# A change to a kernel

A Trainium2 kernel in raw Bass. Each change is traced through the code before it is run; then its result is given, and at the end why.

## The inputs

The reference program's inputs, by name, type and shape:

~~~text
L0_attn_a_hidden_states: float32 [16, 1024, 256]
L0_attn_a_w_qkv: float32 [768, 256]
L0_attn_a_b_qkv: float32 [768]
L0_attn_b_Wq: float32 [256, 256]
L0_attn_b_Wk: float32 [256, 256]
L0_attn_b_Wv: float32 [256, 256]
L0_attn_b_Wo: float32 [256, 256]
L0_attn_b_lambda_q1: float32 [8]
L0_attn_b_lambda_k1: float32 [8]
L0_attn_b_lambda_q2: float32 [8]
L0_attn_b_lambda_k2: float32 [8]
L0_attn_b_subln_g: float32 [16]
L0_ffn_cn_w1: float32 [256, 256]
L0_ffn_cn_b1: float32 [256]
L0_ffn_cn_w2: float32 [256, 128]
L0_ffn_cn_b2: float32 [128]
L0_ffn_cn_w3: float32 [128, 64]
L0_ffn_cn_b3: float32 [64]
L0_ffn_cn_w4: float32 [64, 1]
L0_ffn_cn_b4: float32 [1]
L0_ffn_gc_w1: float32 [256, 128]
L0_ffn_gc_b1: float32 [128]
L0_ffn_gc_w2: float32 [128, 64]
L0_ffn_gc_b2: float32 [64]
L0_ffn_gc_w3: float32 [64, 1]
L0_ffn_gc_b3: float32 [1]
L0_ffn_adaptive_range: float32 [1]
~~~

## The kernel

This version passes the check below. Parts that the changes do not touch are left out, as marked.

~~~python
from contextlib import ExitStack
import concourse.bass as bass
from concourse import mybir
F32 = mybir.dt.float32
BF16 = mybir.dt.bfloat16
ALU = mybir.AluOpType
ACT = mybir.ActivationFunctionType
AX = mybir.AxisListType
P = 128
N, D = 1024, 256
T = N // P
C = D // P
HALF = 512
NB = N // HALF
EPS = 1e-5
LB = 32
LH = 16
LD = D // LH
LC = LH // C
RB = N // LD
DH = 32
DD = 8
DP = DD // 2
VH = DH // 2
VW = 32
G = 4
PS = 3
NG = DH // G
# ... lines 29 to 35 left out
PB = 2
TT = PB * T
CH = PB * NB
LAMBDA_INIT = 0.8 - 0.6 * 2.718281828459045 ** (-0.3 * 12)
def build(nc, a, out, scratch, rows):
    B = a["x"].shape[0]
    PAIRS = B // PB
    with ExitStack() as ctx:
# ... lines 44 to 46 left out
        def sem(name):
            s = ctx.enter_context(nc.semaphore(name))
            sems.append(s)
            return s
        ps = ctx.enter_context(nc.psum_tensor("ps", [P, 8, HALF], F32))
        x = sb("x", [P, TT, D])
        hh = sb("hh", [P, 8 * N])
# ... lines 54 to 84 left out
        hmask = sb("hmask", [P, LC])
        sign = sb("sign", [P, C])
        st = sb("st", [P, TT, 6])
        mv = sb("mv", [P, TT, 2])
        rstd = sb("rstd", [P, TT])
        nhalf = sb("nhalf", [P, TT])
# ... lines 91 to 93 left out
        k7 = sb("k7", [P, 1])
# ... lines 95 to 97 left out
        work = sb("work", [P, 17408])
# ... lines 99 to 105 left out
        xin = vbuf[:, 4 * N:8 * N].rearrange("p (t d) -> p t d", t=TT)
# ... lines 107 to 112 left out
        s_c = sem("s_c")
# ... lines 114 to 129 left out
            def _(sp):
                sp.dma_start(xin[:, :, :], tokens(a["x"], 0, 0, TT)).then_inc(s_x0, 16)
                for dst, src in loads:
                    full = tuple(slice(None) for _ in src.shape)
                    sp.dma_start(dst[full], src).then_inc(s_w, 16)
                sp.wait_ge(s_w, 16 * len(loads))
                sp.wait_ge(s_x0, 16)
            @block.gpsimd
            def _(pool):
                pool.memset(nhalf[:, :], -0.5).then_inc(s_c, 1)
                pool.memset(none[:, :], -1.0).then_inc(s_c, 1)
                pool.wait_ge(s_c, 2)
# ... lines 142 to 145 left out
                def link(ins):
                    done[0] += 1
                    ins.then_inc(s_v0, 1)
                    v.wait_ge(s_v0, done[0])
# ... lines 150 to 167 left out
            def _(act):
                act.wait_ge(s_v0, 16)
                act.activation(lt[:, 2:4], lt[:, 0:2], ACT.Exp).then_inc(s_lam, 1)
        s_v1 = sem("s_v1")
        with nc.Block() as block:
            @block.vector
            def _(v):
                v.wait_ge(s_lam, 1)
                v.tensor_tensor(lt[:, 4:5], lt[:, 3:4], lt[:, 2:3], ALU.subtract).then_inc(s_v1, 1)
                v.wait_ge(s_v1, 1)
                v.tensor_scalar(nlam[:, :], lt[:, 4:5], -LAMBDA_INIT, None, ALU.add).then_inc(s_v1, 1)
# ... lines 179 to 191 stand in the diff
                    def normalised(n):
                        for t in range(4 * n, 4 * n + 4):
                            v.tensor_scalar(h[:, t, :], x[:, t, :], mv[:, t, 0:1], rstd[:, t:t + 1],
                                            ALU.subtract, ALU.mult).then_inc(s_h, 1)
                    def keep(n):
# ... lines 197 to 216 stand in the diff
                        pe.wait_ge(s_h, t + 1)
                        for c in range(C):
                            at = (t % 4) * P
                            mm = pe.transpose(ps[:, 4 * (t // T) + c * NB + t % T // 4, at:at + P],
                                              h[:, t, c * P:(c + 1) * P], ident[:, :])
                        mm.then_inc(s_tp, 1)
                @block.scalar
                def _(act):
                    for n in range(CH):
# ... lines 226 to 238 stand in the diff
            mx, zs, rz = (work[:, o + i * TT * LH:o + (i + 1) * TT * LH].rearrange("p (t h) -> p t h", t=TT)
                          for i in range(3))
            s_qk = sem("la_qk")
            s_qke = sem("la_qke")
            s_val = sem("la_val")
            s_z = sem("la_z")
            s_vz = sem("la_vz")
# ... lines 246 to 252 stand in the diff
            BLK = P // LB
            REGROUP = T + 3
            def qk_bank(b, k):
                return KV[k] * NB if b == 0 else VB + 2 * (k % 2)
            with nc.Block() as block:
                @block.tensor
                def _(pe):
# ... lines 260 to 271 left out
                    def v_piece(b, r):
                        pe.wait_ge(s_qke, (len(KV) + 3 if b else 1) + r // 2)
                        for t in (2 * r, 2 * r + 1):
                            for c in range(C):
                                mm = pe.matmul(ps[:, VB + r, (t % 2) * D:(t % 2 + 1) * D],
                                               hT[:, b, c, t * P:(t + 1) * P],
                                               w_qkv[:, c, 2 * D:3 * D], start=c == 0, stop=c == C - 1)
                        mm.then_inc(s_val, 1)
                    def scores(t):
                        b, tb = t // T, t % T
                        if tb == 0:
# ... lines 283 to 302 stand in the diff
                            for e in range(2):
# ... lines 304 to 310 stand in the diff
                    def regroup(b, k):
                        if k == 0:
                            pe.wait_ge(s_x, T * (b + 1))
                        if b == 0:
                            pe.wait_ge(s_vz, VR + k + 1)
# ... lines 316 to 326 left out
                    for r in range(VR):
                        v_piece(0, r)
                    for t in range(TT + 2):
                        if t < TT:
                            scores(t)
                        if t >= 2:
# ... lines 333 to 372 stand in the diff
                        return ps[:, t % 2, :].rearrange("p (h n) -> p h n", h=LH)
                    def maximum(t):
                        v.wait_ge(s_sc, C * (t + 1))
                        v.tensor_reduce(mx[:, t, :], scores_of(t), AX.X, ALU.max).then_inc(s_mx, 1)
                    def shift(t):
                        v.wait_ge(s_mx, t + 1)
# ... lines 379 to 392 left out
                    def residual(b, k):
                        c, i0 = k // 2, (k % 2) * 8
                        v.wait_ge(s_rg, 4 * b + k + 1)
                        xv, xi = (y[:, T * b + 4 * c:T * b + 4 * c + 4, i0 * LD:(i0 + 8) * LD]
                                  .rearrange("p h (i d) -> p h i d", d=LD) for y in (x, xin))
                        v.tensor_tensor(xv, xi, ps[:, VB + k, :].rearrange("p (i h d) -> p h i d", i=8, d=LD),
                                        ALU.add).then_inc(s_xs, 1)
# ... lines 400 to 406 stand in the diff
                        if t >= 1:
                            total(t - 1)
                        if t < TT:
                            maximum(t)
                        if t >= 1:
                            inverse(t - 1)
                        if t < TT:
# ... lines 414 to 423 stand in the diff
                def _(act):
                    def qk_keep(b, k):
                        m = KV[k]
                        act.wait_ge(s_qk, len(KV) * b + k + 1)
                        src = ps[:, qk_bank(b, k):qk_bank(b, k) + NB, :].rearrange("p b n -> p (b n)")
                        act.activation(qkT[:, b, m, :], src, ACT.Identity, bias=b_qk[:, m:m + 1]).then_inc(s_qke, 1)
                    def exponentials(t):
                        act.wait_ge(s_sd, t + 1)
                        if t >= 2:
                            act.wait_ge(s_pa, BLK * (t - 1))
                        act.activation(pr[t % 2], sd[t % 2], ACT.Exp, scale=LD ** -0.5).then_inc(s_pr, 1)
                    def place(t):
                        act.wait_ge(s_tr, t + 1)
# ... lines 437 to 443 stand in the diff
                    def keep(t):
                        b, tb = t // T, t % T
                        act.wait_ge(s_o, t + 1)
                        act.copy(hT[:, b, :, tb * P:(tb + 1) * P],
                                 ps[:, 2 + t % 2, 0:D].rearrange("p (c n) -> p c n", c=C)).then_inc(s_x, 1)
                    for k in range(len(KV)):
                        qk_keep(0, k)
                    for t in range(TT + 3):
                        if t < TT:
                            exponentials(t)
                        if 1 <= t <= TT:
                            place(t - 1)
                        if t >= 3:
# ... lines 457 to 467 stand in the diff
            tmp = [hT[:, chunk_of(n)[0], :, chunk_of(n)[1]] for n in range(CH)]
            sm = work[:, 16 * N:17 * N]
            gm = sm[:, 0:2 * PB].rearrange("p (c b) -> p c b", c=C)
            ga, gb, gt, gk, base = sm[:, 4:6], sm[0:64, 6:8], sm[:, 8:10], sm[:, 10:12], sm[:, 12:14]
# ... lines 472 to 475 left out
            s_l1, s_eu, s_ev = sem(f"{tag}_l1"), sem(f"{tag}_eu"), sem(f"{tag}_ev")
            s_gm, s_g, s_ga, s_bs = sem(f"{tag}_gm"), sem(f"{tag}_g"), sem(f"{tag}_ga"), sem(f"{tag}_bs")
            s_a1, s_l2, s_a2 = sem(f"{tag}_a1"), sem(f"{tag}_l2"), sem(f"{tag}_a2")
            s_l3, s_a3, s_l4, s_th = sem(f"{tag}_l3"), sem(f"{tag}_a3"), sem(f"{tag}_l4"), sem(f"{tag}_th")
            s_cr, s_rw = sem(f"{tag}_cr"), sem(f"{tag}_rw")
# ... lines 481 to 489 stand in the diff
                    def global_net(layer):
                        if layer == 0:
                            pe.wait_ge(s_gm, PB)
                            for c in range(C):
                                mm = pe.matmul(ps[:, 7, 0:2], g1[:, c, :], gm[:, c, :], start=c == 0,
                                               stop=c == C - 1)
                            mm.then_inc(s_g, 1)
                        elif layer == 1:
                            pe.wait_ge(s_ga, 1)
                            pe.matmul(ps[0:64, 7, 2:4], g2[:, :], ga, start=True, stop=True).then_inc(s_g, 1)
                        else:
                            pe.wait_ge(s_ga, 2)
                            pe.matmul(ps[:, 7, 4:6], g3r[:, :], gb, start=True, stop=True).then_inc(s_g, 1)
                    def layer1(n):
# ... lines 504 to 533 stand in the diff
                            for t in range(4):
# ... lines 535 to 553 stand in the diff
                        act.wait_ge(s_g, 1)
                        act.activation(ga, ps[:, 7, 0:2], ACT.Gelu, bias=c1[:, 0:1], scale=1.0 / N).then_inc(s_ga, 1)
                        act.wait_ge(s_g, 2)
                        act.activation(gb, ps[0:64, 7, 2:4], ACT.Gelu, bias=c2[:, 0:1]).then_inc(s_ga, 1)
                        act.wait_ge(s_g, 3)
# ... lines 559 to 582 stand in the diff
                    def last(group):
                        for n in group:
# ... lines 585 to 615 stand in the diff
                    def link(ins):
                        done[0] += 1
                        ins.then_inc(s_v, 1)
                        v.wait_ge(s_v, done[0])
# ... lines 620 to 633 stand in the diff
                        ck1, ck2, ck3 = (ck[:, b, i, :] for i in range(CYCLES))
                        v.wait_ge(s_ck[b], 16 * (CYCLES - 1))
                        link(v.tensor_tensor(f1[b], ck1, ck2, ALU.mult))
                        link(v.tensor_scalar(f2[b], f1[b], -1.0, 1.0, ALU.mult, ALU.add))
                        link(v.tensor_tensor(f3[b], ck1, ck2, ALU.add))
                        v.wait_ge(s_tz, NB * (b + 1))
# ... lines 640 to 647 left out
                        v.wait_ge(s_f, b + 1)
                    def blocks(y, t):
                        return y[:, t, :].rearrange("p (k q) -> p k q", k=4)
                    def add_twisted(b, t):
                        tt = T * b + t
                        hk, xk = blocks(h, tt), blocks(x, tt)
                        v.scalar_tensor_tensor(out=xk[:, 0:4:3, :], in0=hk[:, 2:0:-1, :], scalar=f7[b][:, t:t + 1],
# ... lines 655 to 721 stand in the diff
                            sp.dma_start(ck[:, b, i, :], rows[i, b, :].rearrange("(t p) -> p t", p=P),
# ... lines 723 to 730 stand in the diff
                    for b in range(PB):
                        sp.wait_ge(s_ck[b], 16 * (CYCLES - 1))
        def diff_project():
            UNITS = PB * 2
            room = [[work[:, (6 * i + k) * N:(6 * i + k + 1) * N] for k in range(6)] for i in range(2)]
# ... lines 736 to 841 left out
        s_tp, s_rz, s_nm, s_at, s_sq = (sem(f"do_{n}") for n in ("tp", "rz", "nm", "at", "sq"))
# ... lines 843 to 908 left out
        def diff_attention(project_pe, project_values, project_dve, project_pool, project_act, project_sp,
# ... lines 910 to 928 left out
            EB, OB = (4, 5, 6), 7
# ... lines 930 to 960 left out
            with nc.Block() as block:
# ... lines 962 to 1066 left out
                def _(v):
                    def reduce(m):
                        g, t, i, r = max_tile(m)
                        b = max_bank(m)
                        if m % STEPS == 0 and g >= 2:
                            v.wait_ge(s_mc, CUTS * (g - 1))
                        v.wait_ge(s_ms, NB * (m + 1))
                        v.tensor_reduce(mfull[:, g % 2, r // ROWS, i * T + t:i * T + t + 1],
                                        ps[:, b:b + NB, :].rearrange("p b n -> p (b n)"), AX.X,
                                        ALU.max).then_inc(s_mr, 1)
                    project_dve(v)
                    for m in range(LAST):
                        reduce(m)
                    for step in (combine, mean_square, normalise):
                        for j in range(2):
                            step(v, j)
# ... lines 1083 to 1086 left out
                        def link(ins):
                            done[0] += 1
                            ins.then_inc(s_mc, 1)
                            pool.wait_ge(s_mc, done[0])
# ... lines 1091 to 1100 left out
                        def link(ins):
                            done[0] += 1
                            ins.then_inc(s_ch, 1)
                            pool.wait_ge(s_ch, done[0])
# ... lines 1105 to 1128 left out
                def _(act):
# ... lines 1130 to 1154 left out
                    for e in CLOCK:
                        if e in EARLY:
                            keep_raw(EARLY.index(e))
                        if 0 <= e < LAST:
                            for n in range(NB):
                                exponentials(NB * e + n)
                        if at(e, TURN) is not None:
# ... lines 1162 to 1168 stand in the diff
                def _(pe):
                    def features(t):
                        if t == T:
# ... lines 1172 to 1193 left out
                @block.vector
                def _(v):
                    def residual(t):
                        v.wait_ge(s_wm, t + 1)
# ... lines 1198 to 1204 stand in the diff
                    for t in range(TT + 1):
                        if t < TT:
# ... lines 1207 to 1212 stand in the diff
                def _(pool):
# ... lines 1214 to 1219 stand in the diff
                        act.wait_ge(s_wt, t + 1)
# ... lines 1221 to 1235 stand in the diff
            nc.all_engine_barrier()
def rope_tables():
    import numpy as np
# ... lines 1239 to 1242 left out
def kernel(**inputs):
# ... lines 1244 to 1256 left out
    A, Bb, F = "L0_attn_a_", "L0_attn_b_", "L0_ffn_"
# ... lines 1258 to 1286 left out
    aps, ins = {}, {}
    for name, v in arrays.items():
        v = np.ascontiguousarray(v)
        ins["in_" + name] = v
        aps[name] = nc.dram_tensor("in_" + name, v.shape, mybir.dt.from_np(v.dtype), kind="ExternalInput").ap()
    shape = arrays["x"].shape
    out = nc.dram_tensor("out_0", shape, F32, kind="ExternalOutput").ap()
    scratch = nc.dram_tensor("scratch", (PB, 2, PARTS, 2, P, N), BF16, kind="Internal").ap()
# ... lines 1295 to 1298 left out
~~~

## The check

Each version is built for the chip and then run in the instruction-level simulator with its race detector on. The run must end, and the outputs must be finite and agree with the reference within bounds. A version can fail by a data race, a semaphore race, a deadlock, NaN or inf, wrong values, a read of memory that it has not written, or a refusal by the build. The simulator fills memory that was never written with NaN and refuses most reads of bytes that still belong to an earlier tile. The race detector takes semaphore waits and drains, with what follows from them, as order. Queue order serves between TensorE's matmuls and transposes, except in the row-tile case below; on another engine it does not order a compute instruction's write after an earlier compute instruction's read, whatever the distance. It also counts as data races, when nothing orders them, two engines on one PSUM bank and 32-partition quadrant, reads included; two matmuls from different row tiles of one tiling mode into one bank and quadrant; and two Pool instructions in which different Q7 cores both read or both write the same 16 partitions, the cores being counted from each operand's start partition. A wait on an engine's compute instruction covers its earlier compute instructions. Most reads of SBUF or PSUM bytes last written under another tensor's name are refused, padding included.

## Change 1, to the kernel above

~~~diff
--- before.py
+++ after.py
@@ -179,13 +179,35 @@
                 for t in range(TT):
                     v.bn_stats(st[:, t, :], xin[:, t, :]).then_inc(s_v1, 1)
                 v.wait_ge(s_v1, 2 + TT)
+                for t in range(TT):
+                    v.bn_aggr(mv[:, t, :], st[:, t, :]).then_inc(s_v1, 1)
+                v.wait_ge(s_v1, 2 + 2 * TT)
+                v.tensor_scalar(rstd[:, :], mv[:, :, 1], EPS, None, ALU.add).then_inc(s_v1, 1)
+            @block.gpsimd
+            def _(pool):
+                pool.wait_ge(s_v1, 3 + 2 * TT)
+                pool.tensor_tensor(rstd[:, :], rstd[:, :], nhalf[:, :], ALU.pow).then_inc(s_c, 1)
+                pool.wait_ge(s_c, 3)
             @block.sync
             def _(sp):
                 for r in (0, ROWS):
                     sp.dma_start(kop[r + KQ:r + KM, :, :, :], a["minus"]).then_inc(s_w, 16)
                 sp.wait_ge(s_w, 16 * (len(loads) + 2))
-        def layernorm(tag, x=x):
-            s_mv, s_rs, s_h, s_tp = (sem(f"{tag}_{n}") for n in ("mv", "rs", "h", "tp"))
+        def spread(v, norm, b):
+            s_mv, s_var, s_rs = norm
+            sequence = slice(T * b, T * (b + 1))
+            v.wait_ge(s_mv, T * (2 * b + 1))
+            for t in range(T * b, T * (b + 1)):
+                v.bn_aggr(mv[:, t, :], st[:, t, :]).then_inc(s_mv, 1)
+            v.wait_ge(s_mv, 2 * T * (b + 1))
+            v.tensor_scalar(rstd[:, sequence], mv[:, sequence, 1], EPS, None, ALU.add).then_inc(s_var, 1)
+        def root(pool, norm, b):
+            s_mv, s_var, s_rs = norm
+            sequence = slice(T * b, T * (b + 1))
+            pool.wait_ge(s_var, b + 1)
+            pool.tensor_tensor(rstd[:, sequence], rstd[:, sequence], nhalf[:, sequence], ALU.pow).then_inc(s_rs, 1)
+        def layernorm(tag, norm=None, x=x):
+            s_h, s_tp = (sem(f"{tag}_{n}") for n in ("h", "tp"))
             with nc.Block() as block:
                 @block.vector
                 def _(v):
@@ -197,20 +219,19 @@
                         b, cols = chunk_of(n)
                         v.wait_ge(s_tp, 4 * (n + 1))
                         v.tensor_copy(hT[:, b, 1, cols], ps[:, 4 * b + NB + n % NB, :])
-                    for t in range(TT):
-                        v.bn_aggr(mv[:, t, :], st[:, t, :]).then_inc(s_mv, 1)
-                    v.wait_ge(s_mv, TT)
-                    v.tensor_scalar(rstd[:, :], mv[:, :, 1], EPS, None, ALU.add).then_inc(s_rs, 1)
-                    v.wait_ge(s_rs, 2)
+                    if norm:
+                        spread(v, norm, 1)
                     for n in range(CH + 1):
                         if n < CH:
+                            if norm and n % NB == 0:
+                                v.wait_ge(norm[2], n // NB + 1)
                             normalised(n)
                         if n >= 1:
                             keep(n - 1)
-                @block.gpsimd
-                def _(pool):
-                    pool.wait_ge(s_rs, 1)
-                    pool.tensor_tensor(rstd[:, :], rstd[:, :], nhalf[:, 0:TT], ALU.pow).then_inc(s_rs, 1)
+                if norm:
+                    @block.gpsimd
+                    def _(pool):
+                        root(pool, norm, 1)
                 @block.tensor
                 def _(pe):
                     for t in range(TT):
@@ -226,13 +247,16 @@
                         b, cols = chunk_of(n)
                         act.wait_ge(s_tp, 4 * (n + 1))
                         act.copy(hT[:, b, 0, cols], ps[:, 4 * b + n % NB, :])
-        def local_attention():
+        def local_attention(norm):
             qkT = work[:, 0:8 * N].rearrange("p (b m n) -> p b m n", b=PB, m=4)
-            zeroed = work[:, 8 * N:16 * N].rearrange("p (b k) -> p b k", b=PB)
-            vz = work[:, 8 * N:16 * N].rearrange("p (b t h w) -> p b t h w", b=PB, t=T, w=2 * LD)
-            vze = work[:, 8 * N:16 * N].rearrange("p (t j e s d) -> p t j e s d", t=TT, e=2, s=2, d=LD)
+            padded = work[:, 8 * N:12 * N]
+            vz = padded.rearrange("p (t h w) -> p t h w", t=T, w=2 * LD)
+            vze = padded.rearrange("p (t j e s d) -> p t j e s d", t=T, e=2, s=2, d=LD)
             PT = [low[:, 2 * N * i:2 * N * (i + 1)].rearrange("p (h n) -> p h n", h=LH) for i in range(2)]
-            kx = [hh[:, i * N:(i + 1) * N].rearrange("p (h n) -> p h n", h=LC) for i in range(4)]
+            cleared = [hh[:, 0:4 * N], work[:, 12 * N:16 * N]]
+            kx = [y.rearrange("p (c h n) -> p c h n", c=C, h=LC) for y in cleared]
+            PAIR = 2 * P
+            KXS = 16 * C * LC
             sd = [qf[:, i * HALF:(i + 1) * HALF].rearrange("p (h n) -> p h n", h=LH) for i in range(2)]
             pr = [qf[:, (2 + i) * HALF:(3 + i) * HALF].rearrange("p (h n) -> p h n", h=LH) for i in range(2)]
             o = 16 * N
@@ -246,7 +270,8 @@
             VB = 4
             KV = (2, 3, 0, 1)
             VR = T // 2
-            s_kx, s_sc, s_mx, s_sd = sem("la_kx"), sem("la_sc"), sem("la_mx"), sem("la_sd")
+            s_kx = [sem(f"la_kx{i}") for i in range(2)]
+            s_sc, s_mx, s_sd = sem("la_sc"), sem("la_mx"), sem("la_sd")
             s_pr, s_zs, s_rz, s_nm = sem("la_pr"), sem("la_zs"), sem("la_rz"), sem("la_nm")
             s_tr, s_pa, s_o, s_x = sem("la_tr"), sem("la_pa"), sem("la_o"), sem("la_x")
             s_rg, s_xs = sem("la_rg"), sem("la_xs")
@@ -283,20 +308,22 @@
                             pe.wait_ge(s_qke, len(KV) * (b + 1))
                         if t >= 2:
                             pe.wait_ge(s_sd, t - 1)
+                        pe.wait_ge(s_kx[t // 2 % 2], KXS * (t // 4 + 1))
                         for c in range(C):
-                            pe.wait_ge(s_kx, C * t + c + 1)
                             for k in range(BLK):
                                 r = slice(k * LB, (k + 1) * LB)
                                 mm = pe.matmul(ps[r, t % 2, c * 256:(c + 1) * 256],
                                                qkT[:, b, c, tb * P + k * LB:tb * P + (k + 1) * LB],
-                                               kx[(C * t + c) % len(kx)][:, :, r],
+                                               kx[t // 2 % 2][:, c, :, t % 2 * P + k * LB:t % 2 * P + (k + 1) * LB],
                                                start=True, stop=True)
                             mm.then_inc(s_sc, 1)
                     def values(t):
                         b, tb = t // T, t % T
                         pe.wait_ge(s_pa, BLK * (t + 1))
-                        if tb == 0:
-                            pe.wait_ge(s_vz, VR * (b + 1))
+                        if b == 0 and tb == 0:
+                            pe.wait_ge(s_vz, VR)
+                        if b and tb % 2 == 0:
+                            pe.wait_ge(s_vz, VR + tb // 2 + 1)
                         if t >= 2:
                             pe.wait_ge(s_x, t - 1)
                         for c in range(C):
@@ -304,7 +331,7 @@
                                 for j in range(4):
                                     i = LC * c + 2 * j + e
                                     mm = pe.matmul(ps[32 * j:32 * (j + 1), 2 + t % 2, c * P:(c + 1) * P],
-                                                   vz[:, b, tb, i, :], PT[t % 2][:, i, :], start=e == 0, stop=e == 1,
+                                                   vz[:, tb, i, :], PT[t % 2][:, i, :], start=e == 0, stop=e == 1,
                                                    skip_group_check=True)
                         mm.then_inc(s_o, 1)
                     pick = ident[:, :].rearrange("p (h e d) -> p e h d", e=2, d=LD)
@@ -333,40 +360,48 @@
                             values(t - 2)
                         if t < 4:
                             qk_piece(1, t)
-                        elif t < 8:
-                            v_piece(1, t - 4)
+                        elif t < 4 + 2 * VR and t % 2 == 0:
+                            v_piece(1, t // 2 - 2)
                         if REGROUP <= t < REGROUP + 4:
                             regroup(0, t - REGROUP)
                     for k in range(4):
                         regroup(1, k)
                 @block.gpsimd
                 def _(pool):
-                    for b in range(PB):
-                        pool.memset(zeroed[:, b, :], 0.0).then_inc(s_z, 1)
+                    pool.memset(cleared[0], 0.0).then_inc(s_z, 1)
+                    pool.memset(padded, 0.0).then_inc(s_z, 1)
+                    pool.memset(cleared[1], 0.0).then_inc(s_z, 1)
                     for i in range(2):
                         pool.memset(PT[i], 0.0).then_inc(s_z, 1)
-                    for t in range(TT):
-                        b, tb = t // T, t % T
-                        if tb == 0:
-                            pool.wait_ge(s_qke, len(KV) * b + 2)
+                    root(pool, norm, 0)
+                @block.sync
+                def _(sp):
+                    for j in range(TT // 2):
+                        b, at = j // (T // 2), j % (T // 2) * PAIR
+                        if j % (T // 2) == 0:
+                            sp.wait_ge(s_qke, len(KV) * b + 2)
+                        if j < 2:
+                            sp.wait_ge(s_z, (1, 3)[j])
+                        else:
+                            sp.wait_ge(s_sc, 2 * C * (j - 1))
                         for c in range(C):
-                            i = C * t + c
-                            if i >= len(kx):
-                                pool.wait_ge(s_sc, i - len(kx) + 1)
-                            pool.tensor_tensor(kx[i % len(kx)],
-                                               qkT[:, b, 2 + c, tb * P:(tb + 1) * P][:, None, :].to_broadcast([P, LC, P]),
-                                               hmask[:, :, None].to_broadcast([P, LC, P]), ALU.mult).then_inc(s_kx, 1)
+                            for i in range(LC):
+                                r = slice(LD * i, LD * (i + 1))
+                                sp.dma_start(kx[j % 2][r, c, i, :],
+                                             qkT[r, b, 2 + c, at:at + PAIR]).then_inc(s_kx[j % 2], 16)
                 @block.vector
                 def _(v):
                     bias = b_v[:, :].rearrange("p (j e d) -> p j e d", e=2, d=LD)
                     def v_keep(b, r):
-                        if r == 0:
-                            v.wait_ge(s_z, b + 1)
+                        if b == 0 and r == 0:
+                            v.wait_ge(s_z, 2)
+                        if b:
+                            v.wait_ge(s_o, 2 * r + 2)
                         v.wait_ge(s_val, VR * b + r + 1)
                         src = ps[:, VB + r, :].rearrange("p (t j e d) -> p t j e d", t=2, e=2, d=LD)
                         for i in range(2):
                             for e in range(2):
-                                ins = v.tensor_tensor(vze[:, T * b + 2 * r + i, :, e, e, :], src[:, i, :, e, :],
+                                ins = v.tensor_tensor(vze[:, 2 * r + i, :, e, e, :], src[:, i, :, e, :],
                                                       bias[:, :, e, :], ALU.add)
                         ins.then_inc(s_vz, 1)
                     def scores_of(t):
@@ -400,7 +435,7 @@
                         if k % 2:
                             v.wait_ge(s_xs, 4 * b + k + 1)
                             for t in range(T * b + 4 * c, T * b + 4 * c + 4):
-                                v.bn_stats(st[:, t, :], x[:, t, :])
+                                v.bn_stats(st[:, t, :], x[:, t, :]).then_inc(norm[0], 1)
                     for r in range(VR):
                         v_keep(0, r)
                     for t in range(TT + 1):
@@ -414,10 +449,12 @@
                             shift(t)
                         if t >= 1:
                             turn(t - 1)
-                        if 5 <= t < 9:
-                            v_keep(1, t - 5)
+                        if 5 <= t < 5 + 2 * VR and t % 2:
+                            v_keep(1, (t - 5) // 2)
                         if REGROUP < t <= REGROUP + 4:
                             residual(0, t - REGROUP - 1)
+                        if t == REGROUP + 4:
+                            spread(v, norm, 0)
                     for k in range(4):
                         residual(1, k)
                 @block.scalar
@@ -437,7 +474,7 @@
                         if t >= 2:
                             act.wait_ge(s_o, t - 1)
                         else:
-                            act.wait_ge(s_z, PB + t + 1)
+                            act.wait_ge(s_z, t + 4)
                         for k in range(BLK):
                             r = slice(k * LB, (k + 1) * LB)
                             act.copy(PT[t % 2][r, :, r], pr[t % 2][r]).then_inc(s_pa, 1)
@@ -457,11 +494,10 @@
                             keep(t - 3)
                         if t < 4:
                             qk_keep(1, t)
-        def ffn(tag, q=None):
+        def ffn(tag, norm, q=None):
             CYCLES = 3
             U, V, pre, a1 = ([work[:, (4 * i + n) * N:(4 * i + n + 1) * N].rearrange("p (m k) -> p m k", m=C)
                               for n in range(CH)] for i in range(4))
-            ah = work[:, 0:4 * N].rearrange("p (t d) -> p t d", t=TT)
             a2 = [qf[:, half(n)] for n in range(CH)]
             a3 = [qf[0:64, half(n)] for n in range(CH)]
             cr = [[low[:, half(CH * i + n)] for n in range(CH)] for i in range(CYCLES - 1)]
@@ -481,9 +517,16 @@
             s_ck = [sem(f"{tag}_ck{b}") for b in range(PB)]
             s_col, s_tz = sem(f"{tag}_col"), sem(f"{tag}_tz")
             s_tm, s_pre, s_q, s_y = sem(f"{tag}_tm"), sem(f"{tag}_pre"), sem(f"{tag}_q"), sem(f"{tag}_y")
-            s_v, s_p, s_ah, s_f = (sem(f"{tag}_{n}") for n in ("v", "p", "ah", "f"))
-            s_xt, s_xo, s_in, s_out = (sem(f"{tag}_{n}") for n in ("xt", "xo", "in", "out"))
-            GROUPS = ((0, 1), (2, 3))
+            s_v, s_p, s_f = (sem(f"{tag}_{n}") for n in ("v", "p", "f"))
+            s_xo, s_in, s_out = (sem(f"{tag}_{n}") for n in ("xo", "in", "out"))
+            A, Z = (0, 1), (2, 3)
+            ORDER = [(i, n) for i, group in ((0, A), (1, A), (0, Z), (2, A), (1, Z), (2, Z)) for n in group]
+            COUPLED = [(i, n) for i, n in ORDER if i < CYCLES - 1]
+            OPENED = [(0, 0), (0, 1), (0, 2), (1, 0), (1, 1), (0, 3), (2, 0), (2, 1), (1, 2), (1, 3), (2, 2), (2, 3)]
+            def nth(order, i, n):
+                return order.index((i, n)) + 1
+            def first_bank(n):
+                return 0 if n == 0 else 4
             with nc.Block() as block:
                 @block.tensor
                 def _(pe):
@@ -504,30 +547,28 @@
                         b, cols = chunk_of(n)
                         for k, w in enumerate((w1, w1t)):
                             if n >= 2:
-                                pe.wait_ge((s_eu, s_ev)[k], C * (n - 1))
+                                pe.wait_ge((s_eu, s_ev)[k], C * n)
                             for m in range(C):
-                                if n == CH - 1 and k == 1 and m == C - 1:
+                                if n == 1 and k == 1 and m == C - 1:
                                     pe.wait_ge(s_ga, 3)
                                 for c in range(C):
-                                    mm = pe.matmul(ps[:, 4 * (n % 2) + 2 * k + m, :], w[:, c, m * P:(m + 1) * P],
+                                    mm = pe.matmul(ps[:, first_bank(n) + 2 * k + m, :], w[:, c, m * P:(m + 1) * P],
                                                    hT[:, b, c, cols], start=c == 0, stop=c == C - 1)
                                 mm.then_inc(s_l1, 1)
-                                if n == CH - 1 and C * k + m < 3:
-                                    if k == 0 and m == 0:
-                                        pe.wait_ge(s_ev, C * (n - 1))
+                                if n == 1 and C * k + m < 3:
                                     global_net(C * k + m)
                     def layer2(i, n):
-                        pe.wait_ge(s_a1, C * (CH * i + n + 1))
+                        pe.wait_ge(s_a1, C * nth(OPENED, i, n))
                         if i == 0:
-                            pe.wait_ge((s_eu, s_ev)[n % 2], C * (3 + n // 2))
+                            pe.wait_ge((s_eu, s_ev)[n % 2], C * (1, 1, CH, CH)[n])
                         for c in range(C):
                             mm = pe.matmul(ps[:, 2 * n, :], w2[:, c, :], a1[n][:, c, :], start=c == 0, stop=c == C - 1)
                         mm.then_inc(s_l2, 1)
                     def layer3(i, n):
-                        pe.wait_ge(s_a2, CH * i + n + 1)
+                        pe.wait_ge(s_a2, nth(ORDER, i, n))
                         pe.matmul(ps[0:64, 2 * n + 1, :], w3[:, :], a2[n], start=True, stop=True).then_inc(s_l3, 1)
                     def layer4(i, n):
-                        pe.wait_ge(s_a3, CH * i + n + 1)
+                        pe.wait_ge(s_a3, nth(ORDER, i, n))
                         if i < CYCLES - 1:
                             pe.matmul(ps[:, 2 * n, :], w4r[:, :], a3[n], start=True, stop=True).then_inc(s_l4, 1)
                         else:
@@ -535,19 +576,26 @@
                                 mm = pe.matmul(ps[:, 2 * n + 1, t:t + 1], a3[n][:, t * P:(t + 1) * P], w4[:, :],
                                                start=True, stop=True)
                             mm.then_inc(s_col, 1)
-                    for n in range(CH):
-                        layer1(n)
-                    for i in range(CYCLES):
-                        for group in GROUPS:
-                            for layer in (layer2, layer3, layer4):
-                                for n in group:
-                                    layer(i, n)
+                    def layers(i, group):
+                        for layer in (layer2, layer3, layer4):
+                            for n in group:
+                                layer(i, n)
+                    layer1(0)
+                    layer1(1)
+                    layers(0, A)
+                    layer1(2)
+                    layers(1, A)
+                    layer1(3)
+                    layers(0, Z)
+                    layers(2, A)
+                    layers(1, Z)
+                    layers(2, Z)
                 @block.scalar
                 def _(act):
                     def layer1(n):
                         for m in range(C):
                             act.wait_ge(s_l1, 2 * C * n + m + 1)
-                            bank = ps[:, 4 * (n % 2) + m, :]
+                            bank = ps[:, first_bank(n) + m, :]
                             act.activation(a1[n][:, m, :], bank, ACT.Gelu, bias=b1[:, m:m + 1]).then_inc(s_a1, 1)
                             act.copy(U[n][:, m, :], bank).then_inc(s_eu, 1)
                     def global_net():
@@ -559,24 +607,24 @@
                         act.activation(gt, ps[:, 7, 4:6], ACT.Tanh, bias=hc3[:, 0:1], scale=0.5).then_inc(s_ga, 1)
                     def inner(i, group):
                         for n in group:
-                            act.wait_ge(s_l2, CH * i + n + 1)
+                            act.wait_ge(s_l2, nth(ORDER, i, n))
                             act.activation(a2[n], ps[:, 2 * n, :], ACT.Gelu, bias=b2[:, 0:1]).then_inc(s_a2, 1)
                         for n in group:
-                            act.wait_ge(s_l3, CH * i + n + 1)
+                            act.wait_ge(s_l3, nth(ORDER, i, n))
                             act.activation(a3[n], ps[0:64, 2 * n + 1, :], ACT.Gelu, bias=b3[:, 0:1]).then_inc(s_a3, 1)
                     def coupling(i, group):
                         for n in group:
-                            act.wait_ge(s_l4, CH * i + n + 1)
+                            act.wait_ge(s_l4, nth(COUPLED, i, n))
                             act.activation(cr[i][n], ps[:, 2 * n, :], ACT.Tanh, bias=hb4[:, 0:1],
                                            scale=0.5).then_inc(s_th, 1)
                             if i == 0 and n == 0:
                                 act.wait_ge(s_bs, 1)
-                            act.wait_ge(s_th, CH * i + n + 1)
+                            act.wait_ge(s_th, nth(COUPLED, i, n))
                             act.activation(cr[i][n], cr[i][n], ACT.Identity, bias=base[:, n // NB:n // NB + 1],
                                            scale=k3[:, 0:1]).then_inc(s_cr, 1)
                     def again(i, group):
                         for n in group:
-                            act.wait_ge(s_pre, CH * i + n + 1)
+                            act.wait_ge(s_pre, nth(COUPLED, i, n))
                             for m in range(C):
                                 act.activation(a1[n][:, m, :], pre[n][:, m, :], ACT.Gelu,
                                                bias=b1[:, m:m + 1]).then_inc(s_a1, 1)
@@ -585,31 +633,27 @@
                             act.wait_ge(s_col, n + 1)
                             act.activation(tz[:, 4 * n:4 * n + 4], ps[:, 2 * n + 1, 0:4], ACT.Tanh, bias=hb4[:, 0:1],
                                            scale=0.5).then_inc(s_tz, 1)
-                    def scaled(b):
-                        act.wait_ge(s_f, b + 1)
-                        for t in range(0, T, 2):
-                            act.activation(ah[:, T * b + t, :], h[:, T * b + t, :], ACT.Identity,
-                                           scale=f5[b][:, t:t + 1]).then_inc(s_ah, 1)
-                    A, Bg = GROUPS
-                    for n in range(CH):
-                        layer1(n)
+                    layer1(0)
+                    layer1(1)
                     global_net()
-                    for i in range(CYCLES - 1):
-                        inner(i, A)
-                        if i:
-                            again(i - 1, Bg)
-                        coupling(i, A)
-                        inner(i, Bg)
-                        again(i, A)
-                        coupling(i, Bg)
-                    i = CYCLES - 1
-                    inner(i, A)
-                    again(i - 1, Bg)
+                    inner(0, A)
+                    coupling(0, A)
+                    layer1(2)
+                    again(0, A)
+                    inner(1, A)
+                    coupling(1, A)
+                    layer1(3)
+                    again(1, A)
+                    inner(0, Z)
+                    coupling(0, Z)
+                    inner(2, A)
                     last(A)
-                    inner(i, Bg)
-                    scaled(0)
-                    last(Bg)
-                    scaled(1)
+                    again(0, Z)
+                    inner(1, Z)
+                    coupling(1, Z)
+                    again(1, Z)
+                    inner(2, Z)
+                    last(Z)
                 @block.vector
                 def _(v):
                     done = [0]
@@ -620,14 +664,19 @@
                     def rows_of(ap):
                         return ap[:, None, :].to_broadcast([P, C, HALF])
                     def couple(i, n):
-                        v.wait_ge(s_cr, CH * i + n + 1)
+                        v.wait_ge(s_cr, nth(COUPLED, i, n))
+                        if i == 0:
+                            v.wait_ge(s_eu, C * (n + 1))
+                            v.wait_ge(s_ev, C * (n + 1))
                         if i:
                             v.wait_ge(s_y, n + 1)
-                            v.wait_ge(s_a1, C * (CH + n + 1))
+                            v.wait_ge(s_a1, C * nth(OPENED, 1, n))
                         v.tensor_tensor(tmp[n], V[n], rows_of(cr[i][n]), ALU.mult).then_inc(s_tm, 1)
-                        v.wait_ge(s_tm, CH * i + n + 1)
+                        v.wait_ge(s_tm, nth(COUPLED, i, n))
                         v.tensor_tensor(pre[n], (pre if i else U)[n], tmp[n], ALU.add).then_inc(s_pre, 1)
                     def turned(n):
+                        v.wait_ge(s_pre, nth(COUPLED, 0, n))
+                        v.tensor_tensor(U[n], U[n], rows_of(cr[0][n]), ALU.mult).then_inc(s_q, 1)
                         v.wait_ge(s_q, n + 1)
                         v.tensor_tensor(V[n], V[n], U[n], ALU.subtract).then_inc(s_y, 1)
                     def factors(b):
@@ -655,67 +704,70 @@
                                                in1=xk[:, 0:4:3, :], op0=ALU.mult, op1=ALU.add).then_inc(s_p, 1)
                         v.scalar_tensor_tensor(out=xk[:, 1:3, :], in0=hk[:, 3::-3, :], scalar=f8[b][:, t:t + 1],
                                                in1=xk[:, 1:3, :], op0=ALU.mult, op1=ALU.add).then_inc(s_p, 1)
-                        if t % 2:
-                            v.wait_ge(s_p, 2 * tt + 2)
-                            v.scalar_tensor_tensor(out=x[:, tt, :], in0=h[:, tt, :], scalar=f5[b][:, t:t + 1],
-                                                   in1=x[:, tt, :], op0=ALU.mult, op1=ALU.add).then_inc(s_xo, 1)
+                        v.wait_ge(s_p, 2 * tt + 2)
+                        v.scalar_tensor_tensor(out=x[:, tt, :], in0=h[:, tt, :], scalar=f5[b][:, t:t + 1],
+                                               in1=x[:, tt, :], op0=ALU.mult, op1=ALU.add).then_inc(s_xo, 1)
                     def statistics(b):
                         for t in range(T * b, T * (b + 1)):
-                            v.wait_ge((s_xt, s_xo)[t % 2], t // 2 + 1)
-                            v.bn_stats(st[:, t, :], x[:, t, :])
+                            v.wait_ge(s_xo, t + 1)
+                            v.bn_stats(st[:, t, :], x[:, t, :]).then_inc(norm[0], 1)
                     def keep(n):
                         for m in range(C):
                             v.wait_ge(s_l1, 2 * C * n + C + m + 1)
-                            v.tensor_copy(V[n][:, m, :], ps[:, 4 * (n % 2) + 2 + m, :]).then_inc(s_ev, 1)
+                            v.tensor_copy(V[n][:, m, :], ps[:, first_bank(n) + 2 + m, :]).then_inc(s_ev, 1)
                     for b in range(PB):
                         v.tensor_reduce(gm[:, :, b], hT[:, b, :, :], AX.X, ALU.add).then_inc(s_gm, 1)
-                    for n in range(CH):
-                        if n == CH - 1:
-                            v.wait_ge(s_ga, 3)
-                            link(v.tensor_tensor(gk, gt, k7[:, 0:1].to_broadcast([P, PB]), ALU.mult))
-                            v.tensor_scalar(base, gk, 0.1, None, ALU.add).then_inc(s_bs, 1)
-                        keep(n)
+                    keep(0)
+                    v.wait_ge(s_ga, 3)
+                    link(v.tensor_tensor(gk, gt, k7[:, 0:1].to_broadcast([P, PB]), ALU.mult))
+                    v.tensor_scalar(base, gk, 0.1, None, ALU.add).then_inc(s_bs, 1)
                     v.wait_ge(s_bs, 1)
-                    v.wait_ge(s_ev, C * CH)
-                    v.wait_ge(s_eu, C * CH)
-                    for n in range(CH):
-                        couple(0, n)
+                    keep(1)
+                    couple(0, 0)
+                    couple(0, 1)
+                    keep(2)
                     turned(0)
                     turned(1)
                     couple(1, 0)
                     couple(1, 1)
+                    keep(3)
+                    if q is not None:
+                        v.wait_ge(s_in, 16)
+                        for b in range(PB):
+                            for t in range(T * b, T * (b + 1)):
+                                v.bn_stats(st[:, t, :], xin[:, t, :]).then_inc(norm[0], 1)
+                            spread(v, norm, b)
+                    couple(0, 2)
+                    couple(0, 3)
                     turned(2)
                     turned(3)
-                    couple(1, 2)
-                    couple(1, 3)
-                    if q is not None:
-                        v.wait_ge(s_in, 16)
-                        for t in range(TT):
-                            v.bn_stats(st[:, t, :], xin[:, t, :])
-                    for b in range(PB):
-                        factors(b)
-                        for t in range(T):
-                            add_twisted(b, t)
-                        if q is None:
-                            statistics(b)
+                    factors(0)
+                    for t in range(T):
+                        if t == 3:
+                            couple(1, 2)
+                        if t == 4:
+                            couple(1, 3)
+                        add_twisted(0, t)
+                    if q is None:
+                        statistics(0)
+                        spread(v, norm, 0)
+                    factors(1)
+                    for t in range(T):
+                        add_twisted(1, t)
+                    if q is None:
+                        statistics(1)
                 @block.gpsimd
                 def _(pool):
-                    for n in range(CH):
-                        pool.wait_ge(s_pre, n + 1)
-                        pool.tensor_tensor(U[n], U[n], cr[0][n][:, None, :].to_broadcast([P, C, HALF]),
-                                           ALU.mult).then_inc(s_q, 1)
-                    for t in range(0, TT, 2):
-                        pool.wait_ge(s_ah, t // 2 + 1)
-                        pool.wait_ge(s_p, 2 * t + 2)
-                        pool.tensor_tensor(x[:, t, :], x[:, t, :], ah[:, t, :], ALU.add).then_inc(s_xt, 1)
+                    for b in range(PB if q is not None else 1):
+                        root(pool, norm, b)
                 @block.sync
                 def _(sp):
                     if q is not None:
                         sp.dma_start(xin[:, :, :], tokens(a["x"], (q + 1) % PAIRS, 0, TT)).then_inc(s_in, 16)
-                    for i in range(CYCLES - 1):
-                        for b in range(PB):
-                            k = PB * i + b
-                            sp.wait_ge(s_cr, CH * i + NB * (b + 1))
+                    for b in range(PB):
+                        for i in range(CYCLES - 1):
+                            k = (CYCLES - 1) * b + i
+                            sp.wait_ge(s_cr, nth(COUPLED, i, NB * b + NB - 1))
                             r0 = HALF * (CH * i + NB * b)
                             sp.dma_start(rows[i, b:b + 1, :], low[0:1, r0:r0 + N]).then_inc(s_rw, 16)
                             sp.wait_ge(s_rw, 16 * (k + 1))
@@ -723,8 +775,7 @@
                                          allow_slow_non_contiguous=True).then_inc(s_ck[b], 16)
                     if q is not None:
                         for t in range(0, TT, 2):
-                            sp.wait_ge(s_xt, t // 2 + 1)
-                            sp.wait_ge(s_xo, t // 2 + 1)
+                            sp.wait_ge(s_xo, t + 2)
                             sp.dma_start(tokens(out, q, t, t + 2), x[:, t:t + 2, :]).then_inc(s_out, 16)
                         sp.wait_ge(s_in, 16)
                         sp.wait_ge(s_out, 16 * TT // 2)
@@ -1162,7 +1213,7 @@
                             keep_maxima(at(e, TURN))
                         if tile_due(e, 1) is not None and tile_due(e, 1) % T == T - 1:
                             keep_output(tile_due(e, 1))
-        def diff_output():
+        def diff_output(norm):
             s_wt, s_we, s_wm, s_wx = (sem(f"do_{n}") for n in ("wt", "we", "wm", "wx"))
             with nc.Block() as block:
                 @block.tensor
@@ -1198,7 +1249,7 @@
                         v.tensor_tensor(x[:, t, :], x[:, t, :], ps[:, 2 + t % 2, 0:D], ALU.add).then_inc(s_wx, 1)
                     def statistics(t):
                         v.wait_ge(s_wx, t + 1)
-                        v.bn_stats(st[:, t, :], x[:, t, :])
+                        v.bn_stats(st[:, t, :], x[:, t, :]).then_inc(norm[0], 1)
                     for step in (combine, mean_square):
                         for j in (2, 3):
                             step(v, j)
@@ -1207,6 +1258,8 @@
                             residual(t)
                         if t >= 1:
                             statistics(t - 1)
+                        if t == T:
+                            spread(v, norm, 0)
                         if t in (1, 2):
                             normalise(v, t + 1)
                 @block.gpsimd
@@ -1214,6 +1267,7 @@
                     for step in (square, inverse_root):
                         for j in (2, 3):
                             step(pool, j)
+                    root(pool, norm, 0)
                 @block.scalar
                 def _(act):
                     for t in range(TT):
@@ -1221,15 +1275,16 @@
                         act.copy(aT[:, t // T, :, t % T * P:(t % T + 1) * P],
                                  ps[:, 4 + t % 4, 0:D].rearrange("p (c n) -> p c n", c=C)).then_inc(s_we, 1)
         with nc.Fori(0, PAIRS, hint_back_edge=True) as q:
-            layernorm("n1", xin)
-            local_attention()
-            layernorm("n2")
-            ffn("f1")
-            layernorm("n3")
+            n1, n2, n3, n4 = ([sem(f"n{i}_{n}") for n in ("mv", "var", "rs")] for i in (1, 2, 3, 4))
+            layernorm("n1", x=xin)
+            local_attention(n2)
+            layernorm("n2", n2)
+            ffn("f1", n3)
+            layernorm("n3", n3)
             diff_attention(*diff_project())
-            diff_output()
-            layernorm("n4")
-            ffn("f2", q)
+            diff_output(n4)
+            layernorm("n4", n4)
+            ffn("f2", n1, q)
             first, last = sems[nonloop].num, sems[-1].num
             assert [s.num for s in sems[nonloop:]] == list(range(first, last + 1))
             nc.vector.sem_clear(range(first, last + 1))
~~~

### Trace

1. Hunks in order.
 - Preamble: gains `bn_aggr`, `rstd` add and a Pool `pow`; touches `s_v1`, `s_c`.
 - `spread`/`root`: new helpers on `mv`, `rstd`, and the `mv/var/rs` semaphores of a norm triple.
 - `layernorm`: only half 1 of the statistics remains here.
 - `local_attention`: `padded` becomes one sequence (work 8N:12N); `kx` becomes two buffers (hh 0:4N, work 12N:16N) filled by SP DMAs on `s_kx[0..1]`; Pool loop removed; `s_z` renumbered; `v_piece`/`v_keep` for b=1 spread out.
 - `ffn`: chunk order, banks (`first_bank`), many semaphore counts by `nth`; `turned` and the last add move to DVE; `ah`, `s_ah`, `s_xt` removed.
 - `diff_output`, loop: pass the triples.

2. Preamble counts. `s_v1` has 2, then 2+16 after `bn_stats`, 2+32 after `bn_aggr`, 3+32 after the add. Pool waits `3 + 2 * TT`, which is 35. The `pow` raises `s_c` to 3 from the two memsets printed; `nhalf` was covered by `wait_ge(s_c, 2)`. This closes.

3. Norm triple. In `local_attention` each odd k of `residual(0,k)` gives 4 `bn_stats`, so `s_mv` is 8 at DVE t = REGROUP+4 = 15. `spread(0)` waits 8·1, adds 8, waits 16. `residual(1,k)` brings 24. `spread(1)` in n2 waits 8·3 = 24, reaches 32, waits 32. `s_var` 1 and 2 feed `root` 0 and 1; `normalised(0)` waits `s_rs` 1, `normalised(2)` waits 2. `diff_output` at t=8 has done `statistics(7)`: 8 again. f1: `statistics(0)` 8, spread 16, `statistics(1)` 24. f2 runs both halves (8, 16, 24, 32) and both roots; n1 with `norm=None` then relies on the block boundary. The passing code already passes `act.copy(hT...)` with no increment to the next block's PE, so that boundary orders completion there.

4. `kx` shapes. LD=16, LC=8, C=2: 2·8·256 = 4096 = 4N, correct. KXS = 16·16 = 256. `scores(t)` uses buffer t//2%2 and waits 256·(t//4+1): t=0,1 buffer 0 at 256; t=2,3 buffer 1 at 256; t=14,15 buffer 1 at 1024. DMA j=2 rewrites buffer 0 after `s_sc` ≥ 4, i.e. `scores(0)`, `scores(1)` finished. All 16 DMAs of a round are waited for in full, and the next round on that semaphore starts only after that wait passed. As the Trainium skill says of DMA completion, only the full 16 per transfer means that the data landed, and the full sum does that here.

5. Who writes the zeros of `kx`? `cleared[0]` is `s_z` 1, `padded` 2, `cleared[1]` 3, PT 4 and 5. SP waits (1,3); `v_keep(0,0)` waits 2; `place(t)` waits t+4. PE inherits the memset through SP's wait and the DMA's increment. Source: `qkT[r, b, 2+c]` comes from KV entries 0 and 1, waited by `4b+2`. Rows outside the head's 16 partitions stay zero, replacing `hmask`.

6. Single `vz`. `v_keep(1,r)` overwrites tiles 2r, 2r+1 and waits `s_o` ≥ 2r+2: `values(0..2r+1)` of b=0 finished. `values(8)` waits `s_vz` 5, `values(10)` 6, `values(14)` 8. vze: 8·8·2·2·16 = 4096, sized right with t=T.

7. Can the DVE wait on `s_o` deadlock? r=3 at DVE t=11 needs `values(7)`, PE t=9, which needs `turn(7)`, DVE t=8; and `s_val` 8 from `v_piece(1,3)` at PE t=10, whose `scores(10)` needs `s_sd` 9 and `values(8)` needs `s_vz` 5 from DVE t=5. `regroup(0,k)` at PE t=11..14 waits `s_vz` 5..8 and reuses bank 4+k after `v_keep(1,k)`. No cycle.

8. Delayed `v_piece(1,r)` reads `hT[:,1]` tiles 2r, 2r+1 at PE t=4+2r, while ACT `keep(8+tb)` writes tile tb there. Is r=3 (tiles 6,7 at PE t=10) overtaken? `keep(14)` needs `s_o` 15 from PE t=16, later than t=10; the Trainium skill has MATMULs complete in program order. Closed.

9. FFN orders. ORDER: 00 01 10 11 02 03 20 21 12 13 22 23. PE `layers` calls and ACT `inner` calls follow exactly that. COUPLED: 00 01 10 11 02 03 12 13; ACT `coupling` 0A,1A,0Z,1Z and DVE `couple` match. `s_a1` writers: layer1(0),(1),(2), again(0,A), layer1(3), again(1,A), again(0,Z), again(1,Z): this is OPENED.

10. Banks. layer1(0) uses 0-3, the others 4-7. Inner layers use 2n and 2n+1. layer1(2) waits `s_eu` 4, `s_ev` 4; layer1(3) waits 6, 6. `layer2(0,0)` waits `s_eu` 2 (banks 0,1), `layer2(0,1)` `s_ev` 2 (banks 2,3), n=2 `s_eu` 8, n=3 `s_ev` 8. Global net in bank 7: its three reads end at `s_ga` 3, waited before layer1(1)'s bank 7. `layer2(1,0)` rewrites bank 0 after `s_a1` 8, which follows `coupling(0,A)` on ACT. No bank meets two engines.

11. FFN cycle check. DVE `keep(2)` needs layer1(2), after layers(0,A), needing `s_a3`. ACT `coupling(0,A)` needs `s_bs`, set before `keep(1)`. `couple(1,0)` needs again(0,A) (`s_pre` 2, done) and `s_cr` 3 from layers(1,A), ahead of layer1(3), which needs `keep(2)`. `keep(3)` precedes layers(0,Z). `factors(0)` needs `s_tz` 2 from last(A), which depends on again(1,A) with `s_pre` 4, done. `couple(1,2)` at t=3 needs `s_cr` 7 after again(0,Z) with `s_pre` 6, done. `factors(1)` follows `s_pre` 8. It runs to the end.

12. DVE hazards. `turned(n)` waits `s_pre` for (0,n), so reads of U and V are over; then `s_q`, `s_y`. `couple(1,n)` waits `s_y` and `s_a1`, so ACT's read of `pre[n]` ended. `tmp` aliases `hT`: layer1(n) finished via `s_cr`, and the `gm` reduction is ordered through `s_gm`, `s_ga`. `add_twisted` waits `s_p` 2tt+2 before the third in-place add; `statistics` waits t+1, the store t+2. `rows`: `s_cr` 2, 4, 6, 8 and `s_rw` 16(k+1) agree. `factors` bodies partly lie in lines left out.

13. Legality. The new Pool work stays in SBUF, and the DMAs are SBUF to SBUF between `work` and `hh`. Those feed the same matmul and the declarations that are printed give no dtype. No operand leaves its tensor.

14. No fault was found. The riskiest new access is `v_keep(1,r)` into the single `vz`, closed by `v.wait_ge(s_o, 2 * r + 2)`; next is the DMA-filled `kx`, closed by `sp.wait_ge(s_sc, 2 * C * (j - 1))`. The forecast is a pass, with doubt left for the omitted lines.

Verdict before the run: it passes the check (chance of passing: 82 in 100).

### Result

The version passed the check. It also gave the right result on a Trainium2 chip.

## Why change 1 passed

A near version failed with a data race:

~~~text
RaceCondition: Single-core race (core 0)
READ(st) without proper synchronization with prior op WRITE(st) which is DVE instruction #204, but this READ is only synchronized with DVE instructions through #203.
Prior Instruction I-1395 : DVE BNStats wait:S[la_xs]>=4 out=[dt.float32@st_set+24:[[96, 128], [1, 6]]] in=[dt.float32@x_set+1024:[[4096, 128], [1, 256]]] 
Current Instruction I-1403 : DVE BNStatsAggregate out=[dt.float32@mv_set+8:[[32, 128], [1, 2]]] in=[dt.float32@st_set+24:[[96, 128], [1, 6]]]  update:S[n2_mv]++1
~~~

From that version to this one:

~~~diff
--- before.py
+++ after.py
@@ -197,7 +197,8 @@
             s_mv, s_var, s_rs = norm
             sequence = slice(T * b, T * (b + 1))
+            v.wait_ge(s_mv, T * (2 * b + 1))
             for t in range(T * b, T * (b + 1)):
                 v.bn_aggr(mv[:, t, :], st[:, t, :]).then_inc(s_mv, 1)
-            v.wait_ge(s_mv, T * (b + 1))
+            v.wait_ge(s_mv, 2 * T * (b + 1))
             v.tensor_scalar(rstd[:, sequence], mv[:, sequence, 1], EPS, None, ALU.add).then_inc(s_var, 1)
         def root(pool, norm, b):
@@ -435,5 +436,5 @@
                             v.wait_ge(s_xs, 4 * b + k + 1)
                             for t in range(T * b + 4 * c, T * b + 4 * c + 4):
-                                v.bn_stats(st[:, t, :], x[:, t, :])
+                                v.bn_stats(st[:, t, :], x[:, t, :]).then_inc(norm[0], 1)
                     for r in range(VR):
                         v_keep(0, r)
@@ -710,5 +711,5 @@
                         for t in range(T * b, T * (b + 1)):
                             v.wait_ge(s_xo, t + 1)
-                            v.bn_stats(st[:, t, :], x[:, t, :])
+                            v.bn_stats(st[:, t, :], x[:, t, :]).then_inc(norm[0], 1)
                     def keep(n):
                         for m in range(C):
@@ -733,7 +734,7 @@
                     if q is not None:
                         v.wait_ge(s_in, 16)
-                        for t in range(TT):
-                            v.bn_stats(st[:, t, :], xin[:, t, :])
                         for b in range(PB):
+                            for t in range(T * b, T * (b + 1)):
+                                v.bn_stats(st[:, t, :], xin[:, t, :]).then_inc(norm[0], 1)
                             spread(v, norm, b)
                     couple(0, 2)
@@ -1249,5 +1250,5 @@
                     def statistics(t):
                         v.wait_ge(s_wx, t + 1)
-                        v.bn_stats(st[:, t, :], x[:, t, :])
+                        v.bn_stats(st[:, t, :], x[:, t, :]).then_inc(norm[0], 1)
                     for step in (combine, mean_square):
                         for j in (2, 3):
~~~

The place most easily broken is the new split of the statistics: `spread` runs `bn_aggr` on the Vector engine in the same stream that has just issued `bn_stats` into `st`. Queue order there does not make the read safe; the Trainium skill's Vector engine page says that the pipeline flush after an instruction does not make a same-engine read after a write safe, and lists a semaphore among the remedies.

Two lines keep it right. Each producer is `v.bn_stats(...).then_inc(norm[0], 1)`, and `spread` opens with `v.wait_ge(s_mv, T * (2 * b + 1))`. With T = 8, half 0 waits for 8 `bn_stats`, adds 8 `bn_aggr` and waits for `2 * T * (b + 1)` = 16; half 1 waits for 24 and then 32.

The near version lacked the increments and the opening wait. Its message names exactly that pair: prior `DVE BNStats`, writing `st_set+24` after `wait:S[la_xs]>=4`, and current `DVE BNStatsAggregate` reading `st_set+24` and incrementing `n2_mv`. The aggregate was synchronized only through instruction #203, the write being #204. Offset 24 is tile 4, at 6 elements a tile: the wait `la_xs` >= 4 is that of `residual(0, 3)`, which stands before tiles 4 to 7.

In the kernel before the change, `bn_stats` in `local_attention` stood in an earlier Block than `layernorm`'s `bn_aggr`; moving `spread(v, norm, 0)` into the same Block likely removed that protection.

The trace in hindsight. The forecast was right. Step 3 decided it: it counts `s_mv` as 8, 16, 24, 32 and so covers the near version's pair, though it does not state that the opening wait is what orders `bn_aggr` after `bn_stats`; step 14 ranks other accesses as riskier.

Step 10 stands: `C * (1, 1, CH, CH)[n]` gives 2, 2, 8, 8. Step 13 is false in one detail: it puts the DMAs "between `work` and `hh`", but `kx[1]` is `work[:, 12 * N:16 * N]`, so the rounds with odd j copy within `work`, from `qkT` in columns 0 to 8N; the two ranges do not overlap.

Step 12 rested partly on left-out lines of `factors`, and step 13 on undeclared dtypes. The pass settles both for the simulator, and the correct chip run supports the result there.

To carry over. When a consumer on the Vector engine is moved into the Block of its producer, check that a wait or an explicit drain orders the two, and that the count of a wait covers the producer's instructions that the read after it depends on.
